# A change to a kernel

A Trainium2 kernel in raw Bass. Each change is traced through the code before it is run; then its result is given, and at the end why.

## The inputs

From the reference program:

~~~python
kernel_name = 'mk_gnn_resnorm_d4_gnn_r32_4e3367'
~~~

The reference program's inputs, by name, type and shape:

~~~text
x: float32 [3125, 128]
src: int32 [103125]
dst: int32 [103125]
edge_attr_32: float32 [103125, 32]
edge_type_50: int32 [103125]
L0_gnn_W: float32 [128, 128]
L0_gnn_att_src: float32 [4, 32]
L0_gnn_att_dst: float32 [4, 32]
L0_gnn_bias: float32 [128]
L0_gnn_bn_gamma: float32 [128]
L0_gnn_bn_beta: float32 [128]
L0_gnn_ln_gamma: float32 [128]
L0_gnn_ln_beta: float32 [128]
L0_gnn_res_W: float32 [128, 128]
L0_gnn_res_b: float32 [128]
L0_gnn_bnres_gamma: float32 [128]
L0_gnn_bnres_beta: float32 [128]
L1_gnn_W: float32 [128, 128]
L1_gnn_b: float32 [128]
L1_gnn_gamma: float32 [128]
L1_gnn_beta: float32 [128]
L2_gnn_bases: float32 [4, 128, 128]
L2_gnn_comps: float32 [50, 4]
L2_gnn_alpha: float32 [50, 1]
L3_gnn_W1: float32 [160, 256]
L3_gnn_b1: float32 [256]
L3_gnn_g1: float32 [256]
L3_gnn_be1: float32 [256]
L3_gnn_W2: float32 [256, 128]
L3_gnn_b2: float32 [128]
L3_gnn_Wu: float32 [256, 128]
L3_gnn_bu: float32 [128]
L3_gnn_gu: float32 [128]
L3_gnn_beu: float32 [128]
~~~

## The kernel

This version passes the check below. Parts that the changes do not touch are left out, as marked.

~~~python
from contextlib import ExitStack
import concourse.bass as bass
from concourse import mybir
F32 = mybir.dt.float32
BF16 = mybir.dt.bfloat16
F16 = mybir.dt.float16
I32 = mybir.dt.int32
ALU = mybir.AluOpType
ACT = mybir.ActivationFunctionType
AX_X = mybir.AxisListType.X
ENG = mybir.EngineType
P = 128
N, E, D = 3125, 103125, 128
HEADS, HC = 4, 32
EDIM, HID = 32, 256
REL, BASES = 50, 4
NT = -(-N // P)
LAST = N - (NT - 1) * P
NPAD = NT * P
PAD_NODE = NPAD - 1
ET = -(-E // P)
SLOTS = ET + NT - 1
SG = -(-SLOTS // P)
SPAD = SG * P
RING = 10
HALF = RING // 2
ITER = SLOTS // RING
assert ITER * RING == SLOTS
ABUFS = 4
GROUP = HALF
GROUPS = SLOTS // GROUP
LONG = 4
LRING = LONG * GROUP
assert GROUPS * GROUP == SLOTS and GROUPS % ABUFS == 2
RING3 = 3 * RING
ITER3 = SLOTS // RING3 - 1
ADD_AHEAD = 22
EDGE_AHEAD = ADD_AHEAD + 2
BATCH3 = RING3 // 2
INV_STEPS, INV_PER_SLOT, INV_SLOTS = 14, 3, 5
BANKS3 = 5
POSITIONS = 2 * BANKS3
MS = 5
EXT3 = HID + EDIM
EDGE3 = EXT3 + EDIM
ROW3 = EDGE3 + 1
NACC = 5
TRASH = NPAD
ACC_ROWS = NPAD + P
BIG = 1e30
LN_SPLIT, BN_SPLIT = 13, 15
EXC = 3 * 2 * HEADS + 2
EXT_AT = 7 * 512 - 14 * EXC
DEG_AT = EXT_AT + NT * EXC
assert NT * D <= EXT_AT and DEG_AT + NT <= 8 * 512
EPS = 1e-5
STAGES = ["slots_made", "base_max", "att_made", "rows_made", "base_scale", "a_zeros", "edge_values",
          "slot_max_made", "carries_made", "max_made", "ex_argument", "loop_argument", "x1_made", "h1_made",
          "l1_ready", "scatter_rows_made", "l2_scaled", "l2_y_parts", "l2_coef_tail", "l2_mixes_done",
          "x3_made", "l3_w1_centered", "l3_w1_ready", "p_made", "l3_ready", "u_normed", "out_made"]
STAGE = {name: n + 1 for n, name in enumerate(STAGES)}
VECS = ["att_src", "att_dst", "bias", "bn_g", "bn_b", "ln_g", "ln_b", "res_b", "bnres_g", "bnres_b",
        "b_l1", "g_l1", "be_l1", "bu", "gu", "beu"]
def gnn_stack(nc, x, src_t, dst_t, typ_t, attr_t, W0, resW, vec, W1T, bases, comps, alpha, W1x, W1e, b1, g1, be1,
              W2, b2, Wu, out):
    with ExitStack() as ctx:
        def sb(name, shape, dt=F32):
            return ctx.enter_context(nc.sbuf_tensor(name, shape, dt))
        def sem(name):
            return ctx.enter_context(nc.semaphore(name))
        events = {}
        def ev(name):
            if name not in events:
                events[name] = sem(name)
            return events[name]
        h_dram = nc.dram_tensor("h_dram", (NPAD, D), F32, kind="Internal").ap()
        pairs_dram = nc.dram_tensor("pairs_dram", (SPAD * 2 * P,), BF16, kind="Internal").ap()
        src_rows_dram = nc.dram_tensor("src_rows_dram", (SPAD * P,), F16, kind="Internal").ap()
        g_dram = nc.dram_tensor("g_dram", (P, SLOTS, D), F32, kind="Internal").ap()
        p_dram = nc.dram_tensor("p_dram", (NPAD, ROW3), F32, kind="Internal").ap()
        slot_dram = [nc.dram_tensor(f"slot_dram{k}", (SPAD, 1), I32, kind="Internal").ap() for k in range(5)]
        acc_dram = [nc.dram_tensor(f"acc_dram{k}", (ACC_ROWS, D), F32, kind="Internal").ap() for k in range(NACC)]
        X = sb("X", [P, NT, D])
        H = sb("H", [P, NT, D])
        ACCB = sb("ACCB", [P, NT * HID])
# ... lines 86 to 91 left out
        ARENA = sb("ARENA", [P, SPAD * 21])
        def carve(buf, at, *dims):
            n = 1
            for d in dims:
                n *= d
            names = "abcd"[:len(dims)]
            return buf[:, at:at + n].rearrange("p (" + " ".join(names) + ") -> p " + " ".join(names),
                                               **dict(zip(names[1:], dims[1:])))
        AS = carve(ARENA, 0, SPAD, 4)
        ADAS = carve(ARENA, SPAD * 4, SPAD, 8)
        EXF = carve(ARENA, SPAD * 13, SPAD, 2 * HEADS)
        EXB = carve(ARENA[:, 0:SPAD * EXC // 2].bitcast(BF16), 0, SPAD, EXC)
        REST = [carve(T12, SPAD * 4 * k, SPAD, HEADS) for k in range(2)]
        DR, SR, TR, DL, HI, LO, VALID, FIRST = [carve(ARENA, SPAD * (12 + k), SG, P) for k in range(8)]
        RI = T12[:, 0:3 * SPAD].bitcast(I32).rearrange("p (k g l) -> p k g l", k=3, l=P)
        HII = T12[:, 3 * SPAD:4 * SPAD].bitcast(I32).rearrange("p (g l) -> p g l", l=P)
        ROWB = carve(T12[:, SPAD * 5:SPAD * 6].bitcast(BF16), 0, 2, SG, P)
        ROWH = carve(T12[:, SPAD * 6:SPAD * 6 + SPAD // 2].bitcast(F16), 0, SG, P)
        spread = ACCB[:, 0:6 * HALF * P].bitcast(BF16)
        BCAST = carve(T12[:, 0:ABUFS * HALF * P].bitcast(BF16), 0, ABUFS, HALF * 2 * P)
        OTB = carve(spread, 0, ABUFS, HALF * 2 * P)
        OTP = carve(spread, 0, ABUFS, HALF, 2, P)
        HIA = carve(spread, 8 * HALF * P, ABUFS, HALF, NT)
        ADNS = carve(spread, 9 * HALF * P, ABUFS, HALF, 3, 8)
        PICK = carve(ACCB, 6 * HALF * P, HALF, NT, HEADS)
        OHB = carve(T12[:, HALF * P + HALF * NT + 3:2 * HALF * P + HALF * NT + 3].bitcast(BF16), 0, 2, HALF, P)
        LOA0 = carve(T12[:, 0:HALF * P].bitcast(BF16), 0, 2, HALF, P)
        HIA0 = carve(T12[:, HALF * P:HALF * P + HALF * NT + 3].bitcast(BF16), 0, 2, HALF, NT)
        VT, AT = carve(T12, 0, SG, HEADS, P), carve(T12, SPAD * 4, SG, HEADS, P)
        FT = carve(ACCB, 0, SG, HEADS, P)
        MT = carve(ACCB, 0, SPAD, HEADS)
        FIRSTC = T12[:, SPAD * 4:SPAD * 5]
        R_FM, R_LM, R_FD, R_LD, R_LINK, R_W = [ARENA[0:HEADS, SPAD * (12 + k):SPAD * (13 + k)] for k in (1, 2, 3, 4, 5, 8)]
        R_CF, R_CB, R_A = [ACCB[0:HEADS, SPAD * (4 + k):SPAD * (5 + k)] for k in range(3)]
        R_OUT = R_LD
        COEF = carve(ARENA, 0, SPAD, BASES)
        YP = [carve(ARENA[:, o:o + NT * 2 * D].bitcast(F16), 0, NT, BASES * D)
              for o in (SPAD * 4, SPAD * 4 + NT * 2 * D)]
        l1r = SPAD * 4
        OHT = carve(ARENA[:, l1r:l1r + RING * 64].bitcast(BF16), 0, 2, HALF, P)
        OTT = carve(ARENA[:, l1r + RING * 64:l1r + RING * 128].bitcast(BF16), 0, 2, HALF, P)
        SRCROWS = carve(ARENA[:, l1r + RING * 128:l1r + RING * 192].bitcast(F16), 0, 2, HALF * P)
        JUNK = carve(ARENA, l1r + RING * 192, 2, P)
        DUP = carve(ARENA, SPAD * 8, SPAD)
        FIRSTSRC = carve(ARENA, SPAD * 9, SPAD)
        l2r = SPAD * 4 + NT * BASES * D
        OH01 = carve(ACCB, 0, RING, P)
        GX = carve(ACCB, RING * P, LRING, P)
        OH2 = carve(ACCB[:, 3 * MS * P:3 * MS * P + MS * P // 2].bitcast(F16), 0, MS, P)
        OT2 = carve(ACCB[:, 4 * MS * P:5 * MS * P].bitcast(F16), 0, MS, 2, P)
        EQ = carve(ACCB, 0, MS, P)
        MSG2 = carve(ACCB, MS * P, 2, MS, P)
        SRCH = ARENA[:, l2r + 8 * P:l2r + 8 * P + SPAD // 2].bitcast(F16)
        assert l2r + 8 * P + SPAD // 2 <= SPAD * 20
        PN = carve(ARENA, 0, NT, ROW3)
        HC3 = carve(ARENA, 0, RING3, ROW3)
        l3r = RING3 * ROW3
        ZB = carve(ARENA, l3r, MS, HID)
        GE = carve(ARENA, l3r + MS * HID, MS, HID)
        l3r += 2 * MS * HID
        AEW = carve(ARENA, l3r, BATCH3, EDIM)
        l3r += BATCH3 * EDIM
        OHX = carve(ARENA, l3r, 2, MS, P)
# ... lines 155 to 159 left out
        DLC = sb("DLC", [P, SPAD], BF16)
        HIC = sb("HIC", [P, SPAD], BF16)
        LOC = sb("LOC", [P, SPAD], BF16)
        SRC = sb("SRC", [P, SPAD])
        SRCI = sb("SRCI", [P, SPAD], I32)
        TYC = sb("TYC", [P, SPAD], BF16)
        SCI = ARENA[:, SPAD * 20:SPAD * 21].bitcast(I32)
        ttab = sb("ttab", [1, 2, SPAD], I32)
        iota = sb("iota", [P, P])
        iotab = sb("iotab", [P, P], BF16)
# ... lines 170 to 172 left out
        identb = sb("identb", [P, P], BF16)
# ... lines 174 to 176 left out
        VEC = sb("VEC", [P, len(VECS), D])
# ... lines 178 to 189 left out
        W1es = sb("W1es", [P, EDGE3])
# ... lines 191 to 194 left out
        ADN = sb("ADN", [P, NT, 8])
        ADNB = carve(ACCB[:, 5000:5000 + 12 * NT].bitcast(BF16), 0, 3, NT, 8)
        zerob = sb("zerob", [P, 2], BF16)
        SMN = carve(T12, 2 * NT * D, 4, NT, 4)
        EXT = carve(T12, 2 * NT * D + 16 * NT, NT, 2 * HEADS + 1)
        DIS = sb("DIS", [P, 2, NT])
        CNT = sb("CNT", [P, NT])
        HAS = sb("HAS", [P, NT])
# ... lines 203 to 211 left out
        SS = sb("SS", [P, 4, RING3])
        GR = sb("GR", [P, RING, D])
        A3 = GR[:, :, :]
        row_stats = carve(GR[:, :, :].rearrange("p a b -> p (a b)"), 0, NT, 6)
        mean_var = carve(GR[:, :, :].rearrange("p a b -> p (a b)"), NT * 6, NT, 2)
        whole_tiles_sum = stat[:, 2, :]
        WIDE = ctx.enter_context(nc.psum_tensor("WIDE", [P, 8 * 512], F32))
        LASTB = WIDE[:, 7 * 512:8 * 512]
        def bank(b, n=512):
            return WIDE[:, b * 512:b * 512 + n]
        NODES = WIDE[:, 0:NT * D].rearrange("p (t f) -> p t f", f=D)
        SUMS = WIDE[:, 0:POSITIONS * HID].rearrange("p (t f) -> p t f", f=HID)
        EXTP = WIDE[:, EXT_AT:EXT_AT + NT * EXC].rearrange("p (t f) -> p t f", f=EXC)
        DEGP = WIDE[:, DEG_AT:DEG_AT + NT]
        def V(name):
            return VEC[:, VECS.index(name), :]
        def over_tiles(v):
            return v.unsqueeze(1).broadcast_to([P, NT, v.shape[-1]])
        def over_features(v, n=D):
            return v.unsqueeze(2).broadcast_to([P, v.shape[1], n])
        landed = [sem(f"gather_landed{q}") for q in range(RING)]
        attr_landed = [sem(f"attr_landed{q}") for q in range(RING)]
# ... lines 234 to 239 left out
        WLOADS = 14 + len(VECS)
        class Chain:
            def __init__(self, eng, s):
                self.eng, self.s, self.n = eng, s, 0
            def __call__(self, ins):
                ins.then_inc(self.s, 1)
                self.n += 1
                self.eng.wait_ge(self.s, self.n)
        ctx.enter_context(nc.allow_non_contiguous_dma(reason="columns of the slot tables, once"))
        block = ctx.enter_context(nc.Block())
        def steps3(engine, body):
            with engine.Fori(0, ITER3) as i:
                for q in range(RING3):
                    body(i, q)
            for q in range(SLOTS - ITER3 * RING3):
                body(ITER3, q)
        def by_groups(engine, body):
            with engine.Fori(0, GROUPS // LONG) as i:
                for g in range(LONG):
                    body(i, g)
            for g in range(GROUPS % LONG):
                body(GROUPS // LONG, g)
        def laps(q):
            return -(-(SLOTS - q) // LRING)
        def before_l1(q):
            return ITER * 16 if q < RING else 0
# ... lines 266 to 268 left out
        def exists(i, q):
            return not isinstance(i, int) or i * RING3 + q < SLOTS
        def fills3(i, q):
            return i * (RING3 // RING) + (q // RING + 1)
        def place_registers(engine, i, q, row):
            return nc.values_load_multi_w_load_instructions(
                places[0:1, row, bass.ds(i * RING3 + q, MS)], engines=[engine], min_val=0,
                max_val=NT - 1 if row == 1 else POSITIONS - 1,
                skip_runtime_bounds_check_because="the slot table is clamped to the node tiles when it is made")[1]
        def tile_registers(engine, i, ahead=0, step=RING, n=RING):
            return nc.values_load_multi_w_load_instructions(
                ttab[0:1, 1, bass.ds(i * step + ahead, n)], engines=[engine], min_val=0, max_val=NT - 1,
                skip_runtime_bounds_check_because="the slot table is clamped to the node tiles when it is made")[1]
        @block.sync
        def _(sp):
            def store_nodes(table, tile):
                return sp.dma_start(table.rearrange("(t p) f -> p t f", p=P), tile)
# ... lines 286 to 347 left out
            def attr_load(i, q):
                if q % RING == 0:
                    edge_tiles[:] = nc.values_load_multi_w_load_instructions(
                        ttab[0:1, 0, bass.ds(i * RING3 + q, RING)], engines=[ENG.SP], min_val=0, max_val=ET - 1,
                        skip_runtime_bounds_check_because="the slot table is clamped to the edge tiles when it is made")[1]
                tile = bass.ds(edge_tiles[q % RING], 1)
                sp.wait_ge(ev("l3_edge_part"), i * RING3 + q + 1)
                sp.dma_start(A3[0:EDIM, q % RING, :], attr_t[tile, :].rearrange("a (f e) -> (a f) e", f=EDIM)
                             ).then_inc(attr_landed[q % RING], 16)
# ... lines 357 to 362 left out
        def _(pool):
            pool.iota(iota[:, :], pattern=[[1, P]], base=0, channel_multiplier=0,
                      allow_small_or_imprecise_dtypes=True).then_inc(ev("iotas"), 1)
            pool.iota(pcol[:, :], pattern=[[0, 1]], base=0, channel_multiplier=1,
                      allow_small_or_imprecise_dtypes=True).then_inc(ev("iotas"), 1)
            pool.iota(jcol[:, :], pattern=[[P, SG]], base=0, channel_multiplier=1,
                      allow_small_or_imprecise_dtypes=True).then_inc(ev("iotas"), 1)
            pool.iota(jend[0:1, 1, :], pattern=[[1, ET]], base=0, channel_multiplier=0,
                      allow_small_or_imprecise_dtypes=True).then_inc(ev("iotas"), 1)
            pool.wait_ge(stage_done, STAGE["slots_made"])
            for k, table in enumerate((dst_t, src_t, typ_t)):
# ... lines 374 to 377 left out
            def row_of(j):
                return bass.IndirectOffsetOnAxis(ap=SRCI[:, j:j + 1], axis=0)
# ... lines 380 to 389 left out
            for j in range(SLOTS):
                q = j % LRING
                if j >= LRING and j % GROUP == 0:
                    pool.wait_ge(ev("l1_sums"), (j - LRING) // GROUP + 1 + 2)
                pool.indirect_dma_start(GX[:, q, :], None, h_dram[:, :], row_of(j)).then_inc(l1_landed[q], 16)
            base = before_l2
# ... lines 396 to 408 left out
            pool.wait_ge(stage_done, STAGE["x3_made"])
            pool.memset(A3, 0.0).then_inc(ev("l3_rings_set"), 1)
            pool.memset(PN[:, :, EXT3:EDGE3], 0.0).then_inc(ev("l3_rings_set"), 1)
            pool.wait_ge(ev("p_stored"), 16)
            base = before_l3
# ... lines 414 to 422 left out
        def _(pe):
            def transpose_nodes(tile):
                for t in range(NT):
                    last = pe.transpose(NODES[:, t, :], tile[:, t, :], ident[:, :])
                return last
            def project(tile_t, w):
                for t in range(NT):
                    last = pe.matmul(NODES[:, t, :], tile_t[:, t, :], w, start=True, stop=True)
                return last
            def node_sums(tile, n):
                pe.wait_ge(bn_in, 2 * n - 1)
                for t in range(BN_SPLIT, NT - 1):
                    pe.matmul(bank(7, D), ones[:, 0:1].broadcast_to([P, P]), tile[:, t, :], start=(t == BN_SPLIT), stop=False)
                pe.matmul(bank(7, D), ones[0:LAST, 0:1].broadcast_to([LAST, P]), tile[0:LAST, NT - 1, :], start=False, stop=False)
                pe.wait_ge(bn_in, 2 * n)
                last = pe.matmul(bank(7, D), ones[:, 0:1].broadcast_to([P, P]), whole_tiles_sum, start=False, stop=True)
                last.then_inc(bn_sums, 1)
# ... lines 440 to 459 left out
            pe.wait_ge(stage_done, STAGE["base_scale"])
            pe.matmul(bank(7, 2), ones[0:1, 0:1].broadcast_to([1, P]), wsum[0:1, 2:4], start=True, stop=True).then_inc(ev("base_scale_spread"), 1)
            pe.wait_ge(stage_done, STAGE["a_zeros"])
            pe.wait_ge(ev("slots_loaded"), 32)
# ... lines 464 to 488 left out
            for n in range(4):
                if n >= 2:
                    pe.wait_ge(ev("end_row_copied"), n - 1)
                for g in range(SG):
                    lane = 0 if n % 2 == 0 else P - 1
                    in_ = VT[:, g, :, lane] if n < 2 else DR[:, g, lane:lane + 1].broadcast_to([P, HEADS])
                    last = pe.transpose(WIDE[0:HEADS, (n % 2) * 1024 + g * P:(n % 2) * 1024 + (g + 1) * P], in_, ident[:, :])
                last.then_inc(ev("end_row"), 1)
            pe.wait_ge(stage_done, STAGE["carries_made"])
            for n, row in enumerate((R_CF, R_CB, R_LINK)):
                for g in range(SG):
                    last = pe.transpose(WIDE[:, 3072 + (n * SG + g) * HEADS:3072 + (n * SG + g + 1) * HEADS],
                                        row[:, g * P:(g + 1) * P], ident[0:HEADS, 0:HEADS])
            last.then_inc(ev("carries_turned"), 1)
            pe.wait_ge(stage_done, STAGE["max_made"])
            for n in range(HEADS + 1):
                if n >= 2:
                    pe.wait_ge(ev("max_copied"), n - 1)
                for g in range(SG):
                    in_ = VT[:, g, n, :] if n < HEADS else FIRST[:, g, :]
                    last = pe.transpose(WIDE[:, (n % 2) * 1024 + g * P:(n % 2) * 1024 + (g + 1) * P], in_, ident[:, :])
                last.then_inc(ev("max_turned"), 1)
            def clear_nodes():
                for b in range(7):
                    last = pe.matmul(bank(b), identb[:, :], zerob[:, 0:1].broadcast_to([P, 512]), start=True, stop=False, skip_group_check=True)
                return last
            pe.wait_ge(ev("max_copied"), HEADS + 1)
            clear_nodes().then_inc(ev("l0_cleared"), 1)
            pe.matmul(bank(7), identb[:, :], zerob[:, 0:1].broadcast_to([P, 512]), start=True, stop=False, skip_group_check=True
                      ).then_inc(ev("l0_cleared"), 1)
            pe.wait_ge(ev("l0_cleared"), 2)
            pe.sem_inc(ev("l0_sums"), LONG)
            def l0_sum(i, g):
                ts = tile_registers(ENG.PE, i, g * GROUP, LRING, GROUP)
                h = g % 2
                pe.wait_ge(ev("l0_onehot_cast"), i * LONG + g + 1)
                pe.wait_ge(ev("l0_messages"), i * LONG + g + 2)
                for k in range(GROUP):
                    q = g * GROUP + k
                    t = bass.ds(ts[k], 1)
                    pe.matmul(NODES[:, t, :].rearrange("p a b -> p (a b)"), OH01[:, h * HALF + k, :], GX[:, q, :],
                              start=False, stop=False, skip_group_check=True)
                    pe.matmul(EXTP[:, t, :].rearrange("p a b -> p (a b)"), OHB[:, h, k, :],
                              EXB[:, bass.ds(i * LRING + q, 1), :].rearrange("p a b -> p (a b)"),
                              start=False, stop=False, skip_group_check=True)
                    last = pe.matmul(DEGP, LOA0[:, h, k, :], HIA0[:, h, k, :], start=False, stop=False,
                                     skip_group_check=True)
                last.then_inc(ev("l0_sums"), 1)
            by_groups(pe, l0_sum)
# ... lines 538 to 554 left out
            def l1_sum(i, g):
                ts = tile_registers(ENG.PE, i, g * GROUP, LRING, GROUP)
                h = g % 2
                n = i * LONG + g + 1
                pe.wait_ge(ev("l1_onehot"), n)
                for k in range(GROUP):
                    q = g * GROUP + k
# ... lines 562 to 594 left out
            def turn(j, q):
                pe.wait_ge(ev("l2_onehot"), j + 1)
                pe.wait_ge(ev("l2_turned_copied"), j + 1)
                turned = bank(7, P).bitcast(F16)
                pe.transpose(turned[:, 0:P], OH2[:, q % MS, :], identh[:, :])
                pe.transpose(turned[:, P:2 * P], SRCH[:, bass.ds(j, 1)].broadcast_to([P, P]), identh[:, :]
                             ).then_inc(ev("l2_turned"), 1)
            def gather(j, q, t):
                pe.wait_ge(ev("l2_turned_copied"), j + 2)
                pe.wait_ge(ev("l2_mixed"), j + 1)
                for k, part in enumerate(YP):
                    last = pe.matmul(bank(q % MS), OT2[:, q % MS, 0, :], part[:, bass.ds(t, 1), :].rearrange("p a b -> p (a b)"),
                                     start=(k == 0), stop=(k == 1))
                last.then_inc(ev("l2_gathered"), 1)
# ... lines 609 to 643 left out
            for t in range(NT):
                if t >= 4:
                    pe.wait_ge(ev("l3_p_copied"), t - 3)
                pe.matmul(bank(t % 4, EXT3), T1[:, t, :], W1xs[:, :], start=True, stop=True).then_inc(ev("l3_p"), 1)
            pe.wait_ge(ev("l3_p_copied"), NT)
            for k in range(2):
                last = pe.transpose(WIDE[:, k * P:(k + 1) * P], W2s[:, k, :], ident[:, :])
            last.then_inc(ev("w2_turned"), 1)
            pe.wait_ge(ev("w2t_copied"), 1)
            for k in range(2):
                pe.matmul(WIDE[:, k * P:(k + 1) * P], W2T[:, k, :], Wus[:, 1, :], start=True, stop=True)
            pe.matmul(WIDE[:, 2 * P:3 * P], b2c[:, :].broadcast_to([P, P]), Wus[:, 1, :], start=True, stop=True
                      ).then_inc(ev("w2u"), 1)
            pe.wait_ge(ev("w2u_copied"), 1)
            project(T1, Wus[:, 0, :]).then_inc(ev("l3_xu"), 1)
            pe.sem_inc(ev("l3_sums"), 2 * MS)
            pe.sem_inc(ev("l3_edge_part"), RING)
            def edge_part(i, q):
                pe.wait_ge(attr_landed[q % RING], fills3(i, q) * 16)
                pe.wait_ge(ev("l3_added"), i * RING3 + q + 1)
                pe.matmul(bank(5 + q % 3, EDGE3), A3[:, q % RING, :], W1es[:, :], start=True, stop=True
                          ).then_inc(ev("l3_edge_part"), 1)
            def sum_step(i, q):
                if q % MS == 0:
                    positions[:] = place_registers(ENG.PE, i, q, 0)
                if exists(i, q + EDGE_AHEAD):
                    edge_part(i, q + EDGE_AHEAD)
                j = i * RING3 + q
                if q % MS == 0:
                    pe.wait_ge(ev("l3_onehot"), i * (RING3 // MS) + q // MS + 1)
                pe.wait_ge(ev("l3_gelu"), j + 1 + MS)
                pe.wait_ge(ev("l3_sums_copied"), j + 1)
                pe.matmul(SUMS[:, bass.ds(positions[q % MS], 1), :].rearrange("p a b -> p (a b)"), OHX[:, q // MS % 2, q % MS, :],
                          GE[:, q % MS, :], start=False, stop=False, skip_group_check=True).then_inc(ev("l3_sums"), 1)
            positions = []
            pe.wait_ge(stage_done, STAGE["l3_ready"])
            for b in range(POSITIONS * HID // 512):
                last = pe.matmul(bank(b), identb[:, :], zerob[:, 0:1].broadcast_to([P, 512]), start=True, stop=False, skip_group_check=True)
            last.then_inc(ev("l3_cleared"), 1)
            for q in range(EDGE_AHEAD):
                edge_part(0, q)
            pe.wait_ge(ev("l3_cleared"), 1)
# ... lines 686 to 696 left out
        def _(act):
            link = Chain(act, act_step)
            devs = [0]
            def copy(dst, src):
                return act.activation(dst, src, ACT.Copy)
            normed = [0]
            def normalise(tile):
                deviation(NT)
                normed[0] += 1
                act.wait_ge(ev("ln_scaled"), normed[0])
                for t in range(LN_SPLIT, NT):
                    last = act.activation(tile[:, t, :], tile[:, t, :], ACT.Identity, bias=stat[:, 0, t:t + 1], scale=stat[:, 3, t:t + 1])
                last.then_inc(ev("ln_normed"), 1)
            def deviation(n):
                devs[0] += 1
                act.wait_ge(var_ready, devs[0])
                act.activation(stat[:, 2, 0:n], stat[:, 1, 0:n], ACT.Sqrt).then_inc(dev_ready, 1)
            act.wait_ge(ev("nodes_turned"), 1)
            copy(ACC1B, NODES).then_inc(ev("nodes_turned_copied"), 1)
            for n, (dst, b) in enumerate([(DLC[:, :], 2), (SRC[:, :], 4), (TYC[:, :], 0), (HIC[:, :], 2), (LOC[:, :], 4)]):
                act.wait_ge(ev("column_turned"), n + 1)
                if n == 1:
                    link(copy(SRCI[:, :], WIDE[:, b * 512:b * 512 + SPAD]))
                copy(dst, WIDE[:, b * 512:b * 512 + SPAD]).then_inc(ev("column_copied"), 1)
            act.sem_inc(ev("a_adas_copied"), 2)
            act.wait_ge(ev("rows_stored"), 48)
            act.wait_ge(stage_done, STAGE["a_zeros"])
            def a_rows(i, b):
                act.wait_ge(ev("a_onehot"), i * ABUFS + b + 1)
                act.dma_start(BCAST[:, b],
                              pairs_dram[bass.ds((i * ABUFS + b) * HALF * 2 * P, HALF * 2 * P)].partition_broadcast(P)
                              ).then_inc(ev(f"a_rows_landed{b}"), 16)
            def a_stage(i, b):
                ts = tile_registers(ENG.Activation, i, b * HALF, ABUFS * HALF, HALF)
                for k in range(HALF):
                    last = copy(ADNS[:, b, k, :, :], ADNB[:, :, bass.ds(ts[k], 1), :].rearrange("p c a b -> p c (a b)"))
                last.then_inc(ev("a_staged"), 1)
            def a_adas(i, b):
                act.wait_ge(ev("a_values"), i * ABUFS + b + 1)
                copy(ADAS[:, bass.ds((i * ABUFS + b) * HALF, HALF), :],
                     bank(2 + b % 2)[:, 0:HALF * 8].rearrange("p (k c) -> p k c", c=8)).then_inc(ev("a_adas_copied"), 1)
# ... lines 738 to 758 left out
            def l0_cast(i, g):
                h = g % 2
                act.wait_ge(ev("l0_onehot"), i * LONG + g + 1)
                copy(OHB[:, h, :, :], OH01[:, h * HALF:(h + 1) * HALF, :]).then_inc(ev("l0_onehot_cast"), 1)
            def l0_load(i, g):
                act.wait_ge(ev("l0_sums"), i * LONG + g + 1)
                act.wait_ge(ev(f"g_stored{g % 2}"), (i * (LONG // 2) + g // 2 + 1) * 16)
                act.dma_start(GX[:, g * GROUP:(g + 1) * GROUP, :], g_dram[:, bass.ds(i * LRING + g * GROUP, GROUP), :]
                              ).then_inc(ev(f"l0_loaded{g}"), 16)
                l0_cast(i, g)
# ... lines 769 to 801 left out
            def copy_turned(j, q):
                act.wait_ge(ev("l2_turned"), j + 1 + MS)
                act.wait_ge(ev("l2_gathered"), j + 1)
                act.wait_ge(ev("l2_equal"), j + 1)
                copy(OT2[:, q % MS, :, :].rearrange("p a b -> p (a b)"), bank(7, P).bitcast(F16)).then_inc(ev("l2_turned_copied"), 1)
            def mix_first(j, q):
                act.wait_ge(ev("l2_gathered"), j + 1 + MS)
                act.wait_ge(ev("l2_summed"), j + 1)
                for b in (1, 0):
                    last = act.activation(MSG2[:, b, q % MS, :], bank(q % MS)[:, b * D:(b + 1) * D], ACT.Copy,
                                          scale=COEF[:, bass.ds(j, 1), b:b + 1].rearrange("p a b -> p (a b)"))
                last.then_inc(ev("l2_mixed_first"), 1)
# ... lines 814 to 841 left out
            act.wait_ge(ev("w2_turned"), 1)
            copy(W2T.rearrange("p k f -> p (k f)"), WIDE[:, 0:2 * P]).then_inc(ev("w2t_copied"), 1)
            act.wait_ge(ev("w2u"), 1)
            link(copy(W2U.rearrange("p k f -> p (k f)"), WIDE[:, 0:2 * P]))
            copy(B2U[:, :], WIDE[:, 2 * P:3 * P]).then_inc(ev("w2u_copied"), 1)
            act.sem_inc(ev("l3_gelu"), MS)
            act.sem_inc(ev("l3_sums_copied"), BANKS3 - 1)
            def gelu(i, q):
                j = i * RING3 + q
                act.wait_ge(ev("l3_normed"), j + 1)
                act.wait_ge(ev("l3_sums"), j + 1 + MS)
                act.activation(GE[:, q % MS, :], ZB[:, q % MS, :], ACT.Gelu).then_inc(ev("l3_gelu"), 1)
            def copy_sums(i, q):
                if q % MS == 0:
                    whence[:] = [place_registers(ENG.Activation, i, q, row) for row in (1, 2)]
                act.wait_ge(ev("l3_sums"), i * RING3 + q + 2 * MS)
                act.wait_ge(ev("l3_sums_copied"), i * RING3 + q + BANKS3 - 1)
                copy(ACC3[:, bass.ds(whence[0][q % MS], 1), :].rearrange("p a b -> p (a b)"),
                     SUMS[:, bass.ds(whence[1][q % MS], 1), :].rearrange("p a b -> p (a b)")).then_inc(ev("l3_sums_copied"), 1)
            def gelu_step(i, q):
                if exists(i, q + 2):
                    gelu(i, q + 2)
                copy_sums(i, q)
# ... lines 865 to 881 left out
        def _(v):
            link = Chain(v, dve_step)
            devs, bns, stages, normed = [0], [0], [], [0]
            def made(name):
                assert name == STAGES[len(stages)]
                stages.append(name)
                v.sem_inc(stage_done, 1)
            def tt(out, a, b, op):
                return v.tensor_tensor(out, a, b, op)
            def ts1(out, a, s, op, s2=None, op2=None):
                if op2 is None:
                    return v.tensor_scalar(out, a, s, None, op)
                return v.tensor_scalar(out, a, s, s2, op, op2)
            def inverse_deviation(n):
                devs[0] += 1
                v.wait_ge(dev_ready, devs[0])
                link(v.reciprocal(stat[:, 3, 0:n], stat[:, 2, 0:n]))
# ... lines 899 to 916 left out
            def affine(tile, gain, shift):
                link(tt(tile, tile, over_tiles(gain), ALU.mult))
                link(tt(tile, tile, over_tiles(shift), ALU.add))
# ... lines 920 to 938 left out
            def leaky(out, z):
                return v.scalar_tensor_tensor(out=out, in0=z, scalar=0.2, in1=z, op0=ALU.mult, op1=ALU.max)
# ... lines 941 to 1015 left out
            link(v.tensor_single_scalar(scalei[0:1, 0:1], wsum[0:1, 1:2].bitcast(I32), 0x7F800000, ALU.bitwise_and))
            link(ts1(wsum[0:1, 2:3], scalei[0:1, 0:1].bitcast(F32), 2.0 ** -7, ALU.mult))
            link(v.reciprocal(wsum[0:1, 3:4], wsum[0:1, 2:3]))
            made("base_scale")
            v.wait_ge(ev("base_scale_spread"), 1)
            link(v.tensor_copy(wsum[:, 2:4], bank(7, 2)))
            link(ts1(bas[:, :, :], bas[:, :, :], wsum[:, 3:4], ALU.mult))
            link(ts1(coef[:, 0:BASES], coef[:, 0:BASES], wsum[0:REL, 2:3], ALU.mult))
            for part in range(3):
                link(v.tensor_copy(coefb[:, part, :], coef[:, 0:BASES]))
                if part < 2:
                    link(tt(coef[:, 0:BASES], coef[:, 0:BASES], coefb[:, part, :], ALU.subtract))
            link(v.memset(zerob[:, :], 0.0))
            for part in range(3):
                link(v.tensor_copy(ADNB[:, part], ADN[:, :, :] if part == 0 else EXT[:, :, 0:8]))
# ... lines 1031 to 1039 left out
            def a_onehot(i, b):
                m = i * ABUFS + b
                v.wait_ge(ev(f"a_rows_landed{b}"), i * 16 + 16)
                if not isinstance(i, int) or m >= 2:
                    v.wait_ge(ev("a_picked"), m - 1)
                ts1(OTB[:, b, :], BCAST[:, b, :], pcol[:, 0:1], ALU.is_equal)
                tt(HIA[:, b, :, :], iotab[:, 0:NT].unsqueeze(1).broadcast_to([P, HALF, NT]),
                   HIC[:, bass.ds(m * HALF, HALF)].unsqueeze(2).broadcast_to([P, HALF, NT]),
                   ALU.is_equal).then_inc(ev("a_onehot"), 1)
            def a_pick(i, b):
                h, n = b % 2, i * ABUFS + b
                v.wait_ge(ev("a_values"), n + 1)
                v.wait_ge(ev("a_picked"), n + 2)
                tt(PICK, bank(h)[:, 0:HALF * NT * HEADS].rearrange("p (k t c) -> p k t c", k=HALF, c=HEADS),
                   HIA[:, b, :, :].unsqueeze(3).broadcast_to([P, HALF, NT, HEADS]), ALU.mult).then_inc(ev("a_masked"), 1)
                v.wait_ge(ev("a_masked"), n + 1)
                v.tensor_reduce(AS[:, bass.ds(n * HALF, HALF), :], PICK.rearrange("p k t c -> p k c t"),
                                AX_X, ALU.add).then_inc(ev("a_picked"), 1)
# ... lines 1058 to 1127 left out
            link(tt(MT, MT, ADAS[:, :, 4:8], ALU.max))
            link(tt(EXF[:, :, 4:8], MT, FIRSTC.unsqueeze(2).broadcast_to([P, SPAD, HEADS]), ALU.mult))
            link(tt(AS, AS, ADAS[:, :, 0:4], ALU.add))
            link(leaky(AS, AS))
# ... lines 1132 to 1146 left out
            v.sem_inc(ev("l0_messages"), 1)
            def l0_messages(i, g):
                at = i * LRING + g * GROUP
                h = g % 2
                column = [P, GROUP, P]
                v.wait_ge(ev("l0_sums"), i * LONG + g + (LONG - 1))
                tt(OH01[:, h * HALF:(h + 1) * HALF, :], iotab[:, :].unsqueeze(1).broadcast_to(column),
                   DLC[:, bass.ds(at, GROUP)].unsqueeze(2).broadcast_to(column), ALU.is_equal).then_inc(ev("l0_onehot"), 1)
                tt(LOA0[:, h, :, :], iotab[:, :].unsqueeze(1).broadcast_to(column),
                   LOC[:, bass.ds(at, GROUP)].unsqueeze(2).broadcast_to(column), ALU.is_equal)
                tt(HIA0[:, h, :, :], iotab[:, 0:NT].unsqueeze(1).broadcast_to([P, GROUP, NT]),
                   HIC[:, bass.ds(at, GROUP)].unsqueeze(2).broadcast_to([P, GROUP, NT]), ALU.is_equal)
                v.wait_ge(ev(f"l0_loaded{g}"), i * 16 + 16)
                messages = GX[:, g * GROUP:(g + 1) * GROUP, :].rearrange("p k (h c) -> p k h c", h=HEADS)
                tt(messages, messages,
                   EXF[:, bass.ds(at, GROUP), 0:HEADS].unsqueeze(3).broadcast_to([P, GROUP, HEADS, HC]),
                   ALU.mult).then_inc(ev("l0_messages"), 1)
            by_groups(v, l0_messages)
# ... lines 1165 to 1170 left out
            EXL = SMN[:, 1, :, :]
            link(ts1(HAS[:, :], CNT[:, :], 1.0, ALU.min))
            link(ts1(HAS[:, :], HAS[:, :], BIG, ALU.mult, -BIG, ALU.add))
            link(tt(SMN[:, 2, :, :], EXT[:, :, HEADS:2 * HEADS], HAS[:, :].unsqueeze(2).broadcast_to([P, NT, HEADS]), ALU.add))
            link(tt(SMN[:, 2, :, :], SMN[:, 2, :, :], ADN[:, :, 4:8], ALU.max))
            link(tt(SMN[:, 2, :, :], SMN[:, 2, :, :], ADN[:, :, 0:4], ALU.add))
# ... lines 1177 to 1215 left out
            made("l1_ready")
            def l1_types(at, h, n):
                v.wait_ge(ev("l1_types_turned"), n)
                for k in range(HALF):
                    last = ts1(OHT[:, h, k, 0:REL], iotab[:, 0:REL], TYC[:, bass.ds(at + k, 1)], ALU.is_equal)
                last.then_inc(ev("l1_type_onehot"), 1)
            def l1_onehot(i, h):
                v.wait_ge(ev("l1_sums"), i * 2 + h + 1)
                tt(OH01[:, h * HALF:(h + 1) * HALF, :], iotab[:, :].unsqueeze(1).broadcast_to([P, HALF, P]),
                   DLC[:, bass.ds(i * RING + h * HALF, HALF)].unsqueeze(2).broadcast_to([P, HALF, P]),
                   ALU.is_equal).then_inc(ev("l1_onehot"), 1)
            l1_types(0, 0, 1)
            with v.Fori(0, ITER) as i:
                for q in range(RING):
                    j = i * RING + q
                    if q % HALF == 0:
                        l1_onehot(i, q // HALF)
                    if q % HALF == 0:
                        v.wait_ge(ev(f"l1_rows_landed{q // HALF}"), i * 16 + 16)
                    v.wait_ge(ev("l1_repeats"), j + 2 * HALF - 1)
                    v.scalar_tensor_tensor(out=JUNK[:, q % 2, :], in0=SRCROWS[:, q // HALF, q % HALF * P:(q % HALF + 1) * P],
                                           scalar=SRC[:, bass.ds(j, 1)], in1=tri[:, :], op0=ALU.is_equal,
                                           op1=ALU.mult, accum_out=DUP[:, bass.ds(j, 1)]).then_inc(ev("l1_repeats"), 1)
                    if q % HALF == 1:
# ... lines 1240 to 1269 left out
            def onehot(j, q):
                v.wait_ge(ev("l2_turned"), j + 1)
                ts1(OH2[:, q % MS, :], iotab[:, :], DLC[:, bass.ds(j, 1)], ALU.is_equal).then_inc(ev("l2_onehot"), 1)
            def equal(j, q):
                v.wait_ge(ev("l2_turned_copied"), j + 2)
                v.wait_ge(ev("l2_summed"), j + 1)
                ts1(EQ[:, q % MS, :], OT2[:, q % MS, 1, :], SRC[:, bass.ds(j, 1)], ALU.is_equal).then_inc(ev("l2_equal"), 1)
            for j in range(5):
                onehot(j, j)
# ... lines 1279 to 1283 left out
                    def mix(b):
                        v.scalar_tensor_tensor(out=MSG2[:, 0, q % MS, :], in0=bank(q % MS)[:, b * D:(b + 1) * D],
                                               scalar=COEF[:, bass.ds(j, 1), b:b + 1].rearrange("p a b -> p (a b)"),
                                               in1=MSG2[:, 0, q % MS, :], op0=ALU.mult, op1=ALU.add
                                               ).then_inc(ev("l2_mixed" if b == BASES - 1 else "l2_mixing"), 1)
# ... lines 1289 to 1303 left out
            made("x3_made")
            for n, w in enumerate((W1xs[:, 0:HID], W1es[0:EDIM, 0:HID], B1[:, 0:HID])):
                k = w.shape[0]
                link(v.tensor_reduce(wsum[0:k, n:n + 1], w, AX_X, ALU.add))
# ... lines 1308 to 1313 left out
            link(ts1(B1[:, HID:EXT3], bank(4, EDIM), 2.0, ALU.mult))
            link(v.tensor_copy(W1es[0:EDIM, HID:EXT3], bank(5, EDIM)[0:EDIM, :]))
            link(v.tensor_copy(W1es[0:EDIM, EXT3:EDGE3], ident[0:EDIM, 0:EDIM]))
            link(tt(W1es[0:EDIM, 0:HID], W1es[0:EDIM, 0:HID], G1[0:EDIM, :], ALU.mult))
            made("l3_w1_ready")
            for t in range(NT):
                v.wait_ge(ev("l3_p"), t + 1)
                tt(PN[:, t, 0:EXT3], bank(t % 4, EXT3), B1[:, :], ALU.add).then_inc(ev("l3_p_copied"), 1)
            for lo, hi in ((0, NT // 2), (NT // 2, NT)):
                v.wait_ge(ev("l3_p_squared"), hi)
                link(tt(PN[:, lo:hi, 0:HID], PN[:, lo:hi, 0:HID], G1[:, :].unsqueeze(1).broadcast_to([P, hi - lo, HID]), ALU.mult))
            v.wait_ge(ev("l3_rings_set"), 2)
            made("p_made")
            v.wait_ge(ev("l3_xu"), 1)
            link(tt(H[:, :, :], NODES, over_tiles(V("bu")), ALU.add))
            v.sem_inc(ev("l3_added"), 3)
            made("l3_ready")
            def add_edge_part(i, q):
                c = q % RING3
                v.wait_ge(ev("l3_edge_part"), i * RING3 + q + 1 + RING)
                v.wait_ge(landed[q % RING], fills3(i, q) * 16 + before_l3)
                tt(HC3[:, c, 0:EDGE3], HC3[:, c, 0:EDGE3], bank(5 + q % 3, EDGE3), ALU.add).then_inc(ev("l3_added"), 1)
            def inverse(i, q, n):
                b, c = i * 2 + q // BATCH3, q % RING3
                size = BATCH3 if not isinstance(i, int) else min(BATCH3, SLOTS - (i * RING3 + q))
                part = slice(c, c + size)
                sums, vv, half_exp, y, a = [SS[:, k, part] for k in (0, 1, 2, 3, 2)]
                if n == 0:
                    v.wait_ge(ev("l3_added"), i * RING3 + q + size + 3)
                else:
                    v.wait_ge(ev("l3_inverse"), b * INV_STEPS + n)
                if n == 0:
                    op = tt(AEW[:, 0:size, :], HC3[:, part, HID:EXT3], HC3[:, part, EXT3:EDGE3], ALU.mult)
                elif n == 1:
                    op = v.tensor_reduce(sums, AEW[:, 0:size, :], AX_X, ALU.add)
                elif n == 2:
                    op = v.scalar_tensor_tensor(out=vv, in0=sums, scalar=HID * EPS, in1=HC3[:, part, EDGE3], op0=ALU.add, op1=ALU.add)
                elif n == 3:
                    op = v.tensor_single_scalar(half_exp.bitcast(I32), vv.bitcast(I32), 1, ALU.arith_shift_right)
                elif n == 4:
                    op = ts1(y.bitcast(I32), half_exp.bitcast(I32), -1.0, ALU.mult, float(0x5f3759df), ALU.add)
                elif n % 3 == 2:
                    op = v.scalar_tensor_tensor(out=a, in0=y, scalar=-0.5, in1=y, op0=ALU.mult, op1=ALU.mult)
                elif n % 3 == 0:
                    op = tt(a, a, vv, ALU.mult)
                else:
                    op = v.scalar_tensor_tensor(out=y, in0=a, scalar=1.5, in1=y, op0=ALU.add, op1=ALU.mult)
                op.then_inc(ev("l3_inverse"), 1)
            def norm(i, q):
                j = i * RING3 + q
                c = q % RING3
                if q % BATCH3 == 0:
                    v.wait_ge(ev("l3_inverse"), (i * 2 + q // BATCH3 + 1) * INV_STEPS)
                v.wait_ge(ev("l3_gelu"), j + 1)
                v.scalar_tensor_tensor(out=ZB[:, q % MS, :], in0=HC3[:, c, 0:HID], scalar=SS[:, 3, c:c + 1], in1=BE1[:, :],
                                       op0=ALU.mult, op1=ALU.add).then_inc(ev("l3_normed"), 1)
            def onehots(i, q):
                g = i * (RING3 // MS) + q // MS
                v.wait_ge(ev("l3_sums"), g * MS + MS)
                tt(OHX[:, q // MS % 2, :, :], iotab[:, :].unsqueeze(1).broadcast_to([P, MS, P]),
                   DLC[:, bass.ds(i * RING3 + q, MS)].unsqueeze(2).broadcast_to([P, MS, P]), ALU.is_equal).then_inc(ev("l3_onehot"), 1)
            def slot_step(i, q):
                first = (q + 2 + INV_SLOTS) // BATCH3 * BATCH3
                k = q + 2 + INV_SLOTS - first
                ahead = k < INV_SLOTS and exists(i, first) and first > 0
                if exists(i, q + ADD_AHEAD):
                    add_edge_part(i, q + ADD_AHEAD)
                if ahead:
                    inverse(i, first, INV_PER_SLOT * k)
                if exists(i, q + 2):
                    norm(i, q + 2)
                if ahead:
                    inverse(i, first, INV_PER_SLOT * k + 1)
                if q % MS == 0 and exists(i, q + MS):
                    onehots(i, q + MS)
                if ahead and INV_PER_SLOT * k + 2 < INV_STEPS:
                    inverse(i, first, INV_PER_SLOT * k + 2)
            for q in range(ADD_AHEAD):
                add_edge_part(0, q)
                if q == BATCH3 - 1:
# ... lines 1394 to 1416 left out
def kernel(**inputs):
# ... lines 1418 to 1422 left out
    def feed(name, a):
        a = np.ascontiguousarray(a)
        arrays[name] = a
        return nc.dram_tensor(name, a.shape, mybir.dt.from_np(a.dtype), kind="ExternalInput").ap()
    def tiles_of_edges(a, pad):
        whole = np.full((ET * P,) + a.shape[1:], pad, a.dtype)
        whole[:E] = a
        return whole.reshape((ET, P) + a.shape[1:])
# ... lines 1431 to 1457 left out
    out = nc.dram_tensor("out_0", (N, D), F32, kind="ExternalOutput").ap()
# ... lines 1459 to 1462 left out
~~~

## The check

Each version is built for the chip and then run in the instruction-level simulator with its race detector on. The run must end, and the outputs must be finite and agree with the reference within bounds. A version can fail by a data race, a semaphore race, a deadlock, NaN or inf, wrong values, a read of memory that it has not written, or a refusal by the build. The simulator fills memory that was never written with NaN and refuses most reads of bytes that still belong to an earlier tile.

## Change 1, to the kernel above

~~~diff
--- before.py
+++ after.py
@@ -35,7 +35,8 @@
 RING3 = 3 * RING
 ITER3 = SLOTS // RING3 - 1
 ADD_AHEAD = 22
-EDGE_AHEAD = ADD_AHEAD + 2
+EDGE_BANKS = 2
+EDGE_AHEAD = ADD_AHEAD + EDGE_BANKS - 1
 BATCH3 = RING3 // 2
 INV_STEPS, INV_PER_SLOT, INV_SLOTS = 14, 3, 5
 BANKS3 = 5
@@ -220,6 +221,7 @@
         def bank(b, n=512):
             return WIDE[:, b * 512:b * 512 + n]
         NODES = WIDE[:, 0:NT * D].rearrange("p (t f) -> p t f", f=D)
+        IOTAP = bank(7, P)
         SUMS = WIDE[:, 0:POSITIONS * HID].rearrange("p (t f) -> p t f", f=HID)
         EXTP = WIDE[:, EXT_AT:EXT_AT + NT * EXC].rearrange("p (t f) -> p t f", f=EXC)
         DEGP = WIDE[:, DEG_AT:DEG_AT + NT]
@@ -661,7 +663,7 @@
             def edge_part(i, q):
                 pe.wait_ge(attr_landed[q % RING], fills3(i, q) * 16)
                 pe.wait_ge(ev("l3_added"), i * RING3 + q + 1)
-                pe.matmul(bank(5 + q % 3, EDGE3), A3[:, q % RING, :], W1es[:, :], start=True, stop=True
+                pe.matmul(bank(5 + q % EDGE_BANKS, EDGE3), A3[:, q % RING, :], W1es[:, :], start=True, stop=True
                           ).then_inc(ev("l3_edge_part"), 1)
             def sum_step(i, q):
                 if q % MS == 0:
@@ -1150,10 +1152,11 @@
                 h = g % 2
                 column = [P, GROUP, P]
                 v.wait_ge(ev("l0_sums"), i * LONG + g + (LONG - 1))
-                tt(OH01[:, h * HALF:(h + 1) * HALF, :], iotab[:, :].unsqueeze(1).broadcast_to(column),
-                   DLC[:, bass.ds(at, GROUP)].unsqueeze(2).broadcast_to(column), ALU.is_equal).then_inc(ev("l0_onehot"), 1)
-                tt(LOA0[:, h, :, :], iotab[:, :].unsqueeze(1).broadcast_to(column),
-                   LOC[:, bass.ds(at, GROUP)].unsqueeze(2).broadcast_to(column), ALU.is_equal)
+                for k in range(GROUP):
+                    last = ts1(OH01[:, h * HALF + k, :], iotab[:, :], DLC[:, bass.ds(at + k, 1)], ALU.is_equal)
+                last.then_inc(ev("l0_onehot"), 1)
+                for k in range(GROUP):
+                    ts1(LOA0[:, h, k, :], iotab[:, :], LOC[:, bass.ds(at + k, 1)], ALU.is_equal)
                 tt(HIA0[:, h, :, :], iotab[:, 0:NT].unsqueeze(1).broadcast_to([P, GROUP, NT]),
                    HIC[:, bass.ds(at, GROUP)].unsqueeze(2).broadcast_to([P, GROUP, NT]), ALU.is_equal)
                 v.wait_ge(ev(f"l0_loaded{g}"), i * 16 + 16)
@@ -1221,9 +1224,9 @@
                 last.then_inc(ev("l1_type_onehot"), 1)
             def l1_onehot(i, h):
                 v.wait_ge(ev("l1_sums"), i * 2 + h + 1)
-                tt(OH01[:, h * HALF:(h + 1) * HALF, :], iotab[:, :].unsqueeze(1).broadcast_to([P, HALF, P]),
-                   DLC[:, bass.ds(i * RING + h * HALF, HALF)].unsqueeze(2).broadcast_to([P, HALF, P]),
-                   ALU.is_equal).then_inc(ev("l1_onehot"), 1)
+                for k in range(HALF):
+                    last = ts1(OH01[:, h * HALF + k, :], iotab[:, :], DLC[:, bass.ds(i * RING + h * HALF + k, 1)], ALU.is_equal)
+                last.then_inc(ev("l1_onehot"), 1)
             l1_types(0, 0, 1)
             with v.Fori(0, ITER) as i:
                 for q in range(RING):
@@ -1326,20 +1329,21 @@
             made("p_made")
             v.wait_ge(ev("l3_xu"), 1)
             link(tt(H[:, :, :], NODES, over_tiles(V("bu")), ALU.add))
-            v.sem_inc(ev("l3_added"), 3)
+            v.sem_inc(ev("l3_added"), EDGE_BANKS)
+            link(v.tensor_copy(IOTAP, iota[:, :]))
             made("l3_ready")
             def add_edge_part(i, q):
                 c = q % RING3
                 v.wait_ge(ev("l3_edge_part"), i * RING3 + q + 1 + RING)
                 v.wait_ge(landed[q % RING], fills3(i, q) * 16 + before_l3)
-                tt(HC3[:, c, 0:EDGE3], HC3[:, c, 0:EDGE3], bank(5 + q % 3, EDGE3), ALU.add).then_inc(ev("l3_added"), 1)
+                tt(HC3[:, c, 0:EDGE3], HC3[:, c, 0:EDGE3], bank(5 + q % EDGE_BANKS, EDGE3), ALU.add).then_inc(ev("l3_added"), 1)
             def inverse(i, q, n):
                 b, c = i * 2 + q // BATCH3, q % RING3
                 size = BATCH3 if not isinstance(i, int) else min(BATCH3, SLOTS - (i * RING3 + q))
                 part = slice(c, c + size)
                 sums, vv, half_exp, y, a = [SS[:, k, part] for k in (0, 1, 2, 3, 2)]
                 if n == 0:
-                    v.wait_ge(ev("l3_added"), i * RING3 + q + size + 3)
+                    v.wait_ge(ev("l3_added"), i * RING3 + q + size + EDGE_BANKS)
                 else:
                     v.wait_ge(ev("l3_inverse"), b * INV_STEPS + n)
                 if n == 0:
@@ -1370,7 +1374,7 @@
             def onehots(i, q):
                 g = i * (RING3 // MS) + q // MS
                 v.wait_ge(ev("l3_sums"), g * MS + MS)
-                tt(OHX[:, q // MS % 2, :, :], iotab[:, :].unsqueeze(1).broadcast_to([P, MS, P]),
+                tt(OHX[:, q // MS % 2, :, :], IOTAP.unsqueeze(1).broadcast_to([P, MS, P]),
                    DLC[:, bass.ds(i * RING3 + q, MS)].unsqueeze(2).broadcast_to([P, MS, P]), ALU.is_equal).then_inc(ev("l3_onehot"), 1)
             def slot_step(i, q):
                 first = (q + 2 + INV_SLOTS) // BATCH3 * BATCH3
~~~

### Trace

1. The diff, hunk by hunk.
- Constants: `EDGE_BANKS = 2`; `EDGE_AHEAD` goes from 24 to 22 + 2 - 1 = 23.
- PSUM: `IOTAP = bank(7, P)`, columns 0 to 127 of bank 7.
- PE `edge_part`: bank `5 + q % 3` becomes `5 + q % 2`.
- `l0_messages`: the wide OH01 and LOA0 compares become five `ts1` each, with DLC or LOC columns as pointer scalars.
- `l1_onehot`: the same for OH01.
- Layer 3 set-up: `l3_added` is seeded with 2, and `iota` is copied into IOTAP.
- `add_edge_part` and `inverse`: the bank index and the wait constant follow EDGE_BANKS.
- `onehots`: the iota input is IOTAP in PSUM instead of `iotab` in SBUF.

2. Constants. NT = 25, ET = 806, SLOTS = 806 + 25 - 1 = 830. RING3 = 30, ITER3 = 27 - 1 = 26, so the tail runs 830 - 780 = 50 slots. LRING = 20 and GROUPS = 166, with two tail groups at i = 41. EDGE3 = 256 + 32 + 32 = 320 columns, inside one bank. SUMS is 10 * 256 = 2560 columns, which is exactly banks 0 to 4. Banks 5 and 6 hold edge parts and bank 7 holds IOTAP, so the three uses are disjoint.

3. Does the two-bank handshake protect a bank before it is rewritten? PE: `pe.wait_ge(ev("l3_added"), i * RING3 + q + 1)`. Edge j into bank 5 + j % 2 needs add j - 2 finished, at which point the count is 2 + (j - 1) = j + 1. Edge 0 needs 1 and edge 1 needs 2, both met by the seed. Edge 2 needs 3, reached after add 0. Edge 400 needs 401, reached after add 398. Edge 829 needs 830, reached after add 827. The count fits exactly.

4. Does each add read the right bank? `add_edge_part` waits for `l3_edge_part >= j + 1 + RING`; PE seeds that with RING, so edge j is complete. The index inside the loop is the local q, possibly above 30; RING3 = 30 is even, so local parity equals slot parity. For q + 23 = 52 the bank is 5, and slot i * 30 + 52 is even too. PE and DVE never touch one edge bank together: edge j + 2 waits for add j.

5. Are all edges issued once? The prologue gives 0 to 22, and `sum_step` gives q + 23. At i = 25, q = 29 the slot is 802, below 830. In the tail, `exists(26, q + 23)` holds while 780 + q + 23 < 830, so up to q = 26, slot 829. The `l3_edge_part` total is still 10 + 830, so `attr_load` sees the same progression.

6. Can the shorter lead close a cycle? In the prologue PE issues edge 22 after add 20. DVE performs adds 0 to 21, all served by edges 0 to 21. `slot_step(0)` starts with add 22, served by prologue edge 22. In the steady state, `slot_step(q)` needs edge q + 22, issued at the top of `sum_step(q - 1)`. That needs add q + 20, made in `slot_step(q - 2)`, and also `sum_step(q - 2)` completed. The latter waits for the gelu of q - 2, whose norm was issued in `slot_step(q - 4)`. With q = 100: add 122 needs edge 122 in `sum_step(99)`; PE first finishes step 98, which needs norm 98 from `slot_step(96)`. Everything DVE waits for depends on its earlier instructions.

7. The one-hot wait in the same loop: at q = 100 `onehots` for slot 105 has g = 21 and waits for `l3_sums >= 110`. The seed is 10, so sums 0 to 99 are needed. `sum_step(99)` needs edge 122, hence add 120 from `slot_step(98)`, and norm 99 from `slot_step(97)`. Both lie behind the DVE position. The attribute loads need edge j - 10 before refill, which leaves ten slots of room. No cycle appears.

8. `inverse` at n = 0 waits for q + size + 2. For the first batch that is 0 + 15 + 2 = 17, reached after adds 0 to 14. For a steady batch `first = q + 7` at k = 0, and add q + 22 = first + 15 was issued just above it, so the batch ending at first + 14 is covered. The last possible value is 830 + 2 = 832, equal to the seed plus 830 adds. Any reader of `l3_added` in the unprinted Pool lines cannot be checked; the printed readers are consistent.

9. Who writes IOTAP before `onehots` reads it? `link(v.tensor_copy(IOTAP, iota[:, :]))` comes before `made("l3_ready")`, and `link` waits for its completion. `iota` is the fp32 tile written by Pool at the start. The write is fp32, satisfying the 4-byte rule for PSUM writes in the Trainium skill's PSUM page. The definition follows `def bank`, so the name resolves.

10. Could something else be using bank 7 at the copy? Layer 2's `turn` and `copy_turned` used bank 7, and layer 2 ends before `made("x3_made")`. The printed layer 3 set-up uses banks 0 to 3 for P, columns 0 to 383 for W2, and NODES, columns 0 to 3199, ending in bank 6. DVE waits for `l3_xu` before the H add and the copy, so PE has finished its project. PE next stops at `STAGE["l3_ready"]`.

11. Could bank 7 be overwritten while layer 3 runs? The clear loop covers `range(POSITIONS * HID // 512)` = banks 0 to 4. Edges go to 5 and 6, and `copy_sums` reads SUMS. DVE alone touches bank 7 there, so no two engines meet in it. Another printed user is `node_sums`, gated by `bn_in`; the unprinted ending of layer 3 is not judged.

12. Is the new `onehots` operand legal? One tensor input is in PSUM (IOTAP, fp32, a zero step over five) and the other, DLC, is in SBUF. The Trainium skill's PSUM page allows VectorE at most one PSUM tensor input, which holds here. Output OHX is in ARENA. Values 0 to 127 are exact in fp32 and bf16, so the equality gives the same mask.

13. `l0_messages`, first trip: at = 0, h = 0. Five `ts1` write OH01[0..4], comparing `iotab` with DLC columns 0 to 4; each scalar is a [P, 1] bf16 slice, which VectorE reads at its own dtype. At i = 20, g = 3: at = 415, h = 1, OH01[5..9], columns 415 to 419. In the tail at i = 41, g = 1: at = 825, ending at column 829. LOA0 uses the same columns of LOC. Shapes and masks match the former wide compare.

14. Does one increment on the fifth instruction announce all five? The Trainium skill gives VectorE as a strict FIFO queue, and its DRAIN section says the next op does not start until the pipe empties; the five ops write disjoint rows. `l1_types` announces five `ts1` the same way. LOA0 and HIA0 carry no increment, but precede the `l0_messages` multiply, whose increment PE awaits. The guard `l0_sums` stays ahead of all rewrites, and PE had awaited `l0_onehot_cast`, so ScalarE's read of the old OH01 is covered too.

15. `l1_onehot`: column i * 10 + h * 5 + k. For i = 82, h = 1, k = 4 that is 829. The `l1_sums` wait still precedes the writes, and the increment count per call is still one. The body of `l1_sum` is partly left out; its printed wait `l1_onehot >= n` is unaffected.

16. Weighing: no fault was found. The riskiest new access is the repeated read of IOTAP in bank 7; it is closed by the linked copy before `made("l3_ready")` together with `5 + q % EDGE_BANKS`, which keeps PE out of bank 7. The remaining doubt lies in unprinted uses of `l3_added` and bank 7. The forecast is a pass.

Verdict before the run: it passes the check (chance of passing: 90 in 100).

### Result

The version passed the check. It also gave the right result on a Trainium2 chip.

## Why change 1 passed

A near version failed with a data race:

~~~text
PsumBankConflict: PSUM bank conflict (core 0): PE WRITE(WIDE) and the earlier DVE READ(WIDE) both use PSUM bank 7, partitions 0-31, and nothing orders them: the earlier instruction is DVE instruction #882 and engine PE is only synchronized with DVE instructions through #880.
Prior Instruction I-22388 : DVE TensorTensor out=[dt.bfloat16@T12_set+640:[[14336, 128], [1, 640]]] in=[dt.float32@WIDE_set+3968:[[4096, 128], [0, 5], [1, 128]], dt.bfloat16@LOC_set:R[DVE_tmp_22389][[896, 128], [1, 5], [0, 128]]] op=AluOpType.is_equal 
[cut]
~~~

From that version to this one (the hunks that bear on the fault; 3 others are left out):

~~~diff
--- before.py
+++ after.py
@@ -36,5 +36,6 @@
 ITER3 = SLOTS // RING3 - 1
 ADD_AHEAD = 22
-EDGE_AHEAD = ADD_AHEAD + 2
+EDGE_BANKS = 2
+EDGE_AHEAD = ADD_AHEAD + EDGE_BANKS - 1
 BATCH3 = RING3 // 2
 INV_STEPS, INV_PER_SLOT, INV_SLOTS = 14, 3, 5
@@ -221,8 +222,8 @@
             return WIDE[:, b * 512:b * 512 + n]
         NODES = WIDE[:, 0:NT * D].rearrange("p (t f) -> p t f", f=D)
+        IOTAP = bank(7, P)
         SUMS = WIDE[:, 0:POSITIONS * HID].rearrange("p (t f) -> p t f", f=HID)
         EXTP = WIDE[:, EXT_AT:EXT_AT + NT * EXC].rearrange("p (t f) -> p t f", f=EXC)
         DEGP = WIDE[:, DEG_AT:DEG_AT + NT]
-        IOTAP = WIDE[:, 8 * 512 - P:8 * 512]
         def V(name):
             return VEC[:, VECS.index(name), :]
@@ -663,5 +664,5 @@
                 pe.wait_ge(attr_landed[q % RING], fills3(i, q) * 16)
                 pe.wait_ge(ev("l3_added"), i * RING3 + q + 1)
-                pe.matmul(bank(5 + q % 3, EDGE3), A3[:, q % RING, :], W1es[:, :], start=True, stop=True
+                pe.matmul(bank(5 + q % EDGE_BANKS, EDGE3), A3[:, q % RING, :], W1es[:, :], start=True, stop=True
                           ).then_inc(ev("l3_edge_part"), 1)
             def sum_step(i, q):
@@ -1021,5 +1022,4 @@
             v.wait_ge(ev("base_scale_spread"), 1)
             link(v.tensor_copy(wsum[:, 2:4], bank(7, 2)))
-            link(v.tensor_copy(IOTAP, iota[:, :]))
             link(ts1(bas[:, :, :], bas[:, :, :], wsum[:, 3:4], ALU.mult))
             link(ts1(coef[:, 0:BASES], coef[:, 0:BASES], wsum[0:REL, 2:3], ALU.mult))
@@ -1153,8 +1153,9 @@
                 column = [P, GROUP, P]
                 v.wait_ge(ev("l0_sums"), i * LONG + g + (LONG - 1))
-                tt(OH01[:, h * HALF:(h + 1) * HALF, :], IOTAP.unsqueeze(1).broadcast_to(column),
-                   DLC[:, bass.ds(at, GROUP)].unsqueeze(2).broadcast_to(column), ALU.is_equal).then_inc(ev("l0_onehot"), 1)
-                tt(LOA0[:, h, :, :], IOTAP.unsqueeze(1).broadcast_to(column),
-                   LOC[:, bass.ds(at, GROUP)].unsqueeze(2).broadcast_to(column), ALU.is_equal)
+                for k in range(GROUP):
+                    last = ts1(OH01[:, h * HALF + k, :], iotab[:, :], DLC[:, bass.ds(at + k, 1)], ALU.is_equal)
+                last.then_inc(ev("l0_onehot"), 1)
+                for k in range(GROUP):
+                    ts1(LOA0[:, h, k, :], iotab[:, :], LOC[:, bass.ds(at + k, 1)], ALU.is_equal)
                 tt(HIA0[:, h, :, :], iotab[:, 0:NT].unsqueeze(1).broadcast_to([P, GROUP, NT]),
                    HIC[:, bass.ds(at, GROUP)].unsqueeze(2).broadcast_to([P, GROUP, NT]), ALU.is_equal)
@@ -1224,7 +1225,7 @@
             def l1_onehot(i, h):
                 v.wait_ge(ev("l1_sums"), i * 2 + h + 1)
-                tt(OH01[:, h * HALF:(h + 1) * HALF, :], IOTAP.unsqueeze(1).broadcast_to([P, HALF, P]),
-                   DLC[:, bass.ds(i * RING + h * HALF, HALF)].unsqueeze(2).broadcast_to([P, HALF, P]),
-                   ALU.is_equal).then_inc(ev("l1_onehot"), 1)
+                for k in range(HALF):
+                    last = ts1(OH01[:, h * HALF + k, :], iotab[:, :], DLC[:, bass.ds(i * RING + h * HALF + k, 1)], ALU.is_equal)
+                last.then_inc(ev("l1_onehot"), 1)
             l1_types(0, 0, 1)
             with v.Fori(0, ITER) as i:
@@ -1329,5 +1330,6 @@
             v.wait_ge(ev("l3_xu"), 1)
             link(tt(H[:, :, :], NODES, over_tiles(V("bu")), ALU.add))
-            v.sem_inc(ev("l3_added"), 3)
+            v.sem_inc(ev("l3_added"), EDGE_BANKS)
+            link(v.tensor_copy(IOTAP, iota[:, :]))
             made("l3_ready")
             def add_edge_part(i, q):
@@ -1335,5 +1337,5 @@
                 v.wait_ge(ev("l3_edge_part"), i * RING3 + q + 1 + RING)
                 v.wait_ge(landed[q % RING], fills3(i, q) * 16 + before_l3)
-                tt(HC3[:, c, 0:EDGE3], HC3[:, c, 0:EDGE3], bank(5 + q % 3, EDGE3), ALU.add).then_inc(ev("l3_added"), 1)
+                tt(HC3[:, c, 0:EDGE3], HC3[:, c, 0:EDGE3], bank(5 + q % EDGE_BANKS, EDGE3), ALU.add).then_inc(ev("l3_added"), 1)
             def inverse(i, q, n):
                 b, c = i * 2 + q // BATCH3, q % RING3
~~~

The place most exposed is `IOTAP` in bank 7. Two engines in one bank and quadrant with nothing ordering them is a conflict, by the message and the Trainium skill's PSUM page.

The near version put the table in the last 128 columns of bank 7 (3968 to 4095) and read it in `l0_messages`. The message names the DVE read with `LOC`, the LOA0 compare. The PE instruction is not printed. Likely it is an `EXTP` or `DEGP` matmul of the previous group: `EXTP` starts at column 3220 and `DEGP` ends at 3894, so both enter bank 7 (from 3584).

The wait `i * LONG + g + (LONG - 1)` with seed 4 lets group n compare once sums 0 to n-2 are done, so sum n-1 may still write. Disjoint columns do not help.

Here layers 0 and 1 compare against `iotab` in SBUF, and `IOTAP` is filled only after `l3_xu`. In layer 3 `5 + q % EDGE_BANKS` keeps edge parts in banks 5 and 6, SUMS holds 0 to 4, and no printed PE line of the slot loop writes bank 7. The near version's `5 + q % 3` reached bank 7 there as well; the message printed for it is from layer 0, so no run shows a conflict there.

The trace in hindsight. Steps 9 to 11 decided it: the linked copy, then no printed PE access to bank 7 in the slot loop. Steps 3 to 8 recount correctly.

Step 14 is false in part: "the next op does not start until the pipe empties". The same Trainium skill page adds that a next op that is not held starts earlier, and that the drain is no visibility fence. The order there rests on the strict FIFO queue.

Step 10 omits `bank(4, EDIM)` and `bank(5, EDIM)`, neither of which is bank 7.

Steps 8, 10, 11 and 15 rested partly on left-out lines; the pass settles their doubts about `l3_added`, other users of bank 7 and `l1_sum` for the simulator. The reported chip run gave the right result.

To carry over. When a constant table moves into PSUM for VectorE to read, check every TensorE write and every ScalarE access to that whole bank during the phase that reads it; disjoint columns do not separate two engines, so order the two, as with waits, or free the bank for that phase, or keep the table in SBUF.
